# A change to a kernel

A Trainium2 kernel in raw Bass. Each change is traced through the code before it is run; then its result is given, and at the end why.

## The inputs

From the reference program:

~~~python
kernel_name = 'mk_gnn_preln_d2_gnn_r8_32da44'
~~~

The reference program's inputs, by name, type and shape:

~~~text
x: float32 [6250, 64]
src: int32 [200000]
dst: int32 [200000]
edge_attr_64: float32 [200000, 64]
L0_gnn_W: float32 [64, 64]
L0_gnn_b: float32 [64]
L1_gnn_msg_W1: float32 [192, 64]
L1_gnn_msg_b1: float32 [64]
L1_gnn_msg_W2: float32 [64, 64]
L1_gnn_msg_b2: float32 [64]
L1_gnn_upd_W1: float32 [128, 64]
L1_gnn_upd_b1: float32 [64]
L1_gnn_upd_W2: float32 [64, 64]
L1_gnn_upd_b2: float32 [64]
~~~

## The kernel

This version passes the check below. Parts that the changes do not touch are left out, as marked.

~~~python
import concourse.bass as bass
from concourse import mybir
from concourse.alu_op_type import AluOpType as ALU
from contextlib import ExitStack
def gnn_two_layers(nc: bass.Bass, x, src, dst, edge_x, l0_w, l0_b, msg_w1, msg_b1, msg_w2, msg_b2,
                   upd_w1, upd_b1, upd_w2, upd_b2, out):
    f32, i32, bf16, fp16 = mybir.dt.float32, mybir.dt.int32, mybir.dt.bfloat16, mybir.dt.float16
    ACT = mybir.ActivationFunctionType
    AX = mybir.AxisListType.X
    N, D = x.shape
    E = src.shape[0]
    P = 128
    NB = 50
    NP = NB * P
    NFULL, NREST = N // P, N % P
    T = 8
    SB = T * P
    NSB = -(-E // SB)
    U = 4
    NIT = NSB // U
    assert NSB % U == 0 and NP >= N + 64
    CH = -(-E // (P * P))
    COLS = CH * P
    W = 64
    PASSES = -(-N // W)
    HI = 50
    LN_EPS = 1e-5
    SLOTS = 8
    HS = -(-N // P)
    KEYS = HS * SLOTS
    BT = P // SLOTS
    NPART = 3
    BW = 2 * W
    MB, MS = 22, 16
    NMIX = 3
    MBR, MSR = 6, 4
    NCB = NMIX * MB + MBR
    S0 = NCB * BT // T
    assert S0 + NMIX * MS + MSR == NSB and MS % U == 0 and MSR % U == 0 and MB % 2 == 0 and MBR % 2 == 0
    ADDS = MB + MS
    OWN = 7
    OWN_AT = (3, 13)
    assert NMIX * len(OWN_AT) * OWN < NB <= (NMIX * len(OWN_AT) + 1) * OWN + OWN
    NCHUNK = -(-NB // T)
    QUAD_BANK = (0, 1, 6, 7)
    NWT = 15
    PT = 3
    PG = T - PT
    CAP = D
    BINS = 10
    BLK = 5
    BIN_NODES = BLK * P
    CHUNKS = BINS * CAP // P
    SLOTS_G = CHUNKS * P
    NPT = NSB * PT
    GE = PT * P
    ROUNDS = GE // CAP
    CENTRE = ROUNDS // 2 * SLOTS_G
    FAR = 8192.0
    MISSED = 1024.0
    SPLIT = 4 * P
    SPREAD_BANK = (5, 6)
    PICK_BANK = (7, 6, 5)
    PACK_BANK = 7
    NPICK = len(PICK_BANK)
    LEAD = 4
    NCODE = -(-NPT // P)
    RT = 42
    RG = RT // PT
    NR = NPT // RT
    MARK = 512.0
    assert BINS * BLK == NB and CHUNKS == 5 and GE < MARK and ROUNDS * SLOTS_G // 2 <= 2048
    assert NR * RT == NPT and NR % 2 == 0 and RT * BINS <= 512 and NSB % 2 == 0 and LEAD <= U
    src_dram = nc.dram_tensor("src_by_tile", (P, COLS), i32, kind="Internal").ap()
    g_dram = nc.dram_tensor("g_rows", (NP, D), f32, kind="Internal").ap()
    a_dram = nc.dram_tensor("a_rows", (NP, D), f32, kind="Internal").ap()
    b_dram = nc.dram_tensor("b_rows", (NP, D), f32, kind="Internal").ap()
    cnt_dram = nc.dram_tensor("count_by_node", (NB, P), f32, kind="Internal").ap()
    code_dram = nc.dram_tensor("slot_code", (NPT, P), fp16, kind="Internal").ap()
    def wide(ap, axis, n):
        shape = list(ap.shape)
        shape[axis] = n
        return ap.broadcast_to(shape)
    ctx = ExitStack()
    with ctx:
        def sb(name, shape, dt=f32):
            return ctx.enter_context(nc.sbuf_tensor(name, shape, dt))
        def sem(name):
            return ctx.enter_context(nc.semaphore(name))
# ... lines 90 to 138 left out
        X = sb("X", [P, NB, D])
        H = sb("H", [P, NB + 1, D])
        Y = sb("Y", [P, NB, D])
        Z = sb("Z", [P, NB, D])
# ... lines 143 to 160 left out
        wb = sb("wb", [P, U, D])
        eoT = sb("eoT", [P, 2, T, P])
# ... lines 163 to 175 left out
        chunk_cur = sb("chunk_cur", [P, 2, PT, CHUNKS], fp16)
# ... lines 177 to 209 left out
        rank_oh = y_flat[:, 0:o].bitcast(fp16).rearrange("p (a t s) -> p a t s", a=2, t=PT)
        slot_col = y_flat[:, o:o + CHUNKS].bitcast(fp16).rearrange("p (a c) -> p a c", a=2)
# ... lines 212 to 215 left out
        C_USED = -(-(o + CHUNKS * NPART * D) // (T * D))
# ... lines 217 to 222 left out
        psum = ctx.enter_context(nc.psum_tensor("psum", [P, 8, 512], f32))
# ... lines 224 to 286 left out
        acc_add = [sem(f"acc_add{l}") for l in range(3)]
# ... lines 288 to 322 left out
        packed_copied = sem("packed_copied")
        slot_src_done = sem("slot_src_done")
        slot_src_copied = sem("slot_src_copied")
        pick_ready = sem("pick_ready")
        picked = sem("picked")
        picked_copied = sem("picked_copied")
# ... lines 329 to 334 left out
        E_ROWS = E // P - (CH - 1) * P
        E_REST = E - (E // P) * P
        src_v, dst_v = (t[0:(CH - 1) * P * P].rearrange("(c q e) -> q c e", q=P, e=P) for t in (src, dst))
        TAIL = E // P * P
        def ahead(i, k, a):
            return i + (k + a) // U, (k + a) % U
        def at(i, k, a):
            j = k + a
            if isinstance(i, int):
                s = i * U + j
                return (s // U, s % U) if 0 <= s < NSB else None
            return i + j // U, j % U
        def opening(i, k):
            return isinstance(i, int) and i * U + k < 2
        def for_stages(eng, step):
            for k in range(-LEAD, 0):
                step(0, k)
            with eng.Fori(0, NIT - 1) as i:
                for k in range(U):
                    step(i, k)
            for k in range(U):
                step(NIT - 1, k)
        def for_superblocks(eng, step):
            with eng.Fori(0, NIT - 1) as i:
                for k in range(U):
                    step(i, k, False)
            for k in range(U):
                step(NIT - 1, k, True)
        def mixed_bodies(eng, step):
            for j in range(MB):
                step(0, j, body)
            with eng.Fori(1, NMIX) as i:
                for j in range(MB):
                    step(i, j, body)
            for j in range(MBR):
                step(NMIX, j, last_body)
        def gathered_at(j, steps, count):
            q = -(-j * count // steps)
            return q if -(-(j + 1) * count // steps) > q else None
        def order_of_adds(steps, count):
            at = [gathered_at(j, steps, count) for j in range(steps)]
            place_gathered, place_counted, n = [], [], 0
            for j in range(steps):
                if j and at[j - 1] is not None:
                    place_gathered.append(n)
                    n += 1
                place_counted.append(n)
                n += 1
            assert n == steps + count
            return at, place_gathered, place_counted
# ... lines 385 to 387 left out
        def _(sp):
            sp.wait_ge(s_pad, 1)
            for n, (view, t) in enumerate(((dst_v, dst), (src_v, src))):
# ... lines 391 to 397 left out
                if n == 0:
# ... lines 399 to 413 left out
                    for k in range(U):
                        sp.dma_start(wb[0:D, k, :], msg_w1[2 * D:3 * D, :]).then_inc(s_wc, 16)
            sp.wait_ge(s_srci, 1)
            sp.dma_start(src_dram, srci[:, :]).then_inc(s_srcd, 16)
# ... lines 418 to 442 left out
            def load_codes(r, s, k):
                sp.wait_ge(from_slot_ready, r * NSB + s + 1)
                sp.dma_start(code_row[:, k % 2, :].rearrange("p (t e) -> p t e", e=P),
                             wide(code_dram[bass.ds(s * PT, PT), :].rearrange("(a t) e -> a t e", a=1), 0, P)
                             ).then_inc(code_in[k % 2], 16)
            def load_indices(s, k):
                sp.dma_start(idx[:, k, 0:PG], src_dram[:, bass.ds(s * T, PG)]).then_inc(idx_in[1][k], 16)
            def load_edges(s, k, tiles=T, rest=None):
                if rest is None:
                    for half in range(2):
                        sp.dma_start(eo[:, k, half * 4:half * 4 + 4, 0:D],
                                     edge_x[bass.ds(s * SB + half * 4 * P, 4 * P), :].rearrange("(t p) d -> p t d", p=P)
                                     ).then_inc(e_in[k], 16)
                else:
                    sp.dma_start(eo[:, k, 0:tiles, 0:D],
                                 edge_x[s * SB:s * SB + tiles * P, :].rearrange("(t p) d -> p t d", p=P)).then_inc(e_in[k], 16)
                    sp.dma_start(eo[0:rest, k, tiles, 0:D], edge_x[s * SB + tiles * P:E, :]).then_inc(e_in[k], 16)
            def load_window(s, k):
                b0 = sp.value_load(base_i[0:1, bass.ds(s, 1)], min_val=0, max_val=NP - W)
                sp.dma_start(wb[D:2 * D, k, :], b_dram[bass.ds(b0, W), :]).then_inc(b_in[k], 16)
            def load_superblock(r, i, k, tiles=T, rest=None):
                s = i * U + k
                n = r * NSB + s
                if not (isinstance(i, int) and s + 1 >= NSB):
                    sp.wait_ge(added, n + 2)
                    load_indices(s + 1, (k + 1) % U)
                if not (isinstance(i, int) and s == 0):
                    sp.wait_ge(summed[1], n + 1)
                    load_edges(s, k, tiles, rest)
                load_window(s, k)
                load_codes(r, s, k)
# ... lines 474 to 515 left out
        def _(pool):
# ... lines 517 to 543 left out
            def link(ins):
                steps[0] += 1
                ins.then_inc(s_pool, 1)
                pool.wait_ge(s_pool, steps[0])
# ... lines 548 to 559 left out
            G = nc.gpsimd
# ... lines 561 to 591 left out
            def gather(ring, k, visit, table):
                pool.wait_ge(idx_in[ring][k], 16 * visit)
                pool.sem_inc(s_turn, 1)
                for t in range(PG if ring == 1 else T):
                    pool.indirect_dma_start(out=rows[:, k, t, :], out_offset=None, in_=table,
                                            in_offset=bass.IndirectOffsetOnAxis(ap=idx[:, k, t:t + 1], axis=0)
                                            ).then_inc(gathered[ring][k], 16)
            def gather_passes(ring, count, slots, used, table):
                pool.sem_inc(counts_reset[ring], 1)
                with pool.Fori(0, count) as r:
                    with pool.Fori(0, NIT) as i:
                        for k in slots:
                            gather(ring, k, r * NIT + i + 1, table)
                    pool.wait_ge(used, (r + 1) * NSB + U)
                    pool.sem_inc(s_turn, 1)
                    pool.inc_swdge_sem([gathered[ring][k] for k in slots],
                                       [16 * (PG if ring == 1 else T) * NIT for k in slots], mode="sub")
                    pool.sem_inc(counts_reset[ring], 1)
# ... lines 610 to 633 left out
        def _(dve):
            chain = [0]
            def link(ins):
                chain[0] += 1
                ins.then_inc(s_v, 1)
                dve.wait_ge(s_v, chain[0])
            V = nc.vector
# ... lines 641 to 661 left out
            def count_bad(t, ap, limit, op, valid=None):
                link(V.tensor_scalar(t, ap, limit, None, op))
                if valid is not None:
                    link(V.scalar_tensor_tensor(t, valid, 0.0, t, ALU.is_ge, ALU.mult))
                link(V.tensor_reduce(general[:, :], t, AX, ALU.add))
                link(V.tensor_tensor(bad[:, :], bad[:, :], general[:, :], ALU.add))
# ... lines 668 to 724 left out
            NBT = NSB * T // BT
# ... lines 726 to 781 left out
            def bc(t):
                return wide(t[:, :].rearrange("p (b d) -> p b d", d=1), 2, D)
            def layer_norm_relu(n):
                link(V.tensor_reduce(s1[:, :], X[:, :, :], AX, ALU.add))
                link(V.tensor_scalar(mean[:, :], s1[:, :], 1.0 / D, None, ALU.mult))
                link(V.tensor_tensor(Y[:, :, :], X[:, :, :], bc(mean), ALU.subtract))
                link(V.tensor_tensor(Z[:, :, :], Y[:, :, :], Y[:, :, :], ALU.mult))
                V.tensor_reduce(s2[:, :], Z[:, :, :], AX, ALU.add).then_inc(s_var[n], 1)
                dve.wait_ge(s_std[n], 1)
                link(V.reciprocal(rstd[:, :], std[:, :]))
                V.scalar_tensor_tensor(H[:, 1:NB + 1, :], Y[:, :, :], 0.0, bc(rstd), ALU.max, ALU.mult).then_inc(s_hready[n], 1)
            def edge_pass_setup(r, layer):
                link_r(V.tensor_scalar(pass_tmp[:, :], base_pass[:, :], general[:, :], None, ALU.mult))
                link_r(V.scalar_tensor_tensor(base[:, :], base_fast[:, :], fast[:, :], pass_tmp[:, :], ALU.mult, ALU.add))
                link_r(V.tensor_copy(base_i[:, :], base[0:1, :]))
                link_r(V.tensor_scalar(base_pass[:, :], base_pass[:, :], float(W), None, ALU.add))
                base3 = wide(base[:, :].rearrange("p (s t) -> p s t", t=1), 2, T)
                V.tensor_tensor(rel[:, :, :], dst3, base3, ALU.subtract).then_inc(s_pass[layer], 1)
                dve.wait_ge(s_pass[layer], r + 1)
                dve.sem_inc(s_turn, 1)
            s_setup = [None]
            def link_r(ins):
                n, r, s, per = s_setup[0]
                s_setup[0] = (n + 1, r, s, per)
                ins.then_inc(s, 1)
                dve.wait_ge(s, r * per + n + 1)
            def window_onehots(s, out_slot):
                return V.tensor_tensor(out_slot, wide(iota_w.rearrange("p (t c) -> p t c", t=1), 1, T),
                                       wide(rel2[:, bass.ds(s * T, T)].rearrange("p (t c) -> p t c", c=1), 2, W), ALU.is_equal)
# ... lines 811 to 836 left out
            def count_onehots(i, j, g):
                tile = i * MB * BT + j * BT + g * T
                dve.wait_ge(counted, tile + T)
                V.tensor_tensor(one_lo[:, g, :, :], digit[:, :, :],
                                wide(src_lo[:, bass.ds(tile, T)].rearrange("p (c t) -> p c t", c=1), 1, P), ALU.is_equal)
                for t in range(T):
                    V.tensor_scalar(keys[:, g * T + t, :], key_digit[:, :], key_of[:, bass.ds(tile + t, 1)], None,
                                    ALU.is_equal).then_inc(key_ready, 1)
            def slot_sums(i, j):
                V.tensor_scalar(slot_oh[:, j % 2, :], iota_bw[:, :], slot_node[:, bass.ds(i * MB + j - 2, 1)], None, ALU.is_equal)
                dve.wait_ge(multiplied, i * MB + j + 1)
                V.tensor_reduce(part[:, j % 2, :], psum[:, 4 + j % 2, 0:NPART * D].rearrange("p (k d) -> p d k", d=D), AX,
                                ALU.add).then_inc(part_ready, 1)
            def add_counted(i, j, b0, place_):
                dve.wait_ge(placed, i * MB + j - 1)
                dve.wait_ge(acc_add[0], i * ADDS + place_ + 1)
                V.tensor_tensor(acc[0:D, bass.ds(b0, BW)], acc[0:D, bass.ds(b0, BW)], psum[0:D, 6, 0:BW],
                                ALU.add).then_inc(acc_add[0], 1)
            def own_terms(chunk, step, after):
                blocks = slice(chunk * OWN, min(NB, chunk * OWN + OWN)) if isinstance(chunk, int) else bass.ds(chunk * OWN, OWN)
                n = blocks.stop - blocks.start if isinstance(chunk, int) else OWN
                if after is not None:
                    dve.wait_ge(s_own, after)
                if step < 2:
                    per = wide(dis[:, blocks].rearrange("p (b d) -> p b d", d=1), 2, D) if step == 0 else (
                        wide(b_l0[:, :].rearrange("p (b d) -> p b d", b=1), 1, n))
                    V.tensor_tensor(Y[:, blocks, :], Y[:, blocks, :], per, (ALU.mult, ALU.add)[step]).then_inc(s_own, 1)
                else:
                    held = H[:, 1:NB + 1, :]
                    V.tensor_tensor(X[:, blocks, :], X[:, blocks, :], held[:, blocks, :], ALU.add).then_inc(s_own, 1)
            def mixed_step(i, j, order):
# ... lines 868 to 889 left out
                if came is not None:
                    dve.wait_ge(summed[0], i * MS + came + U + 1)
                    dve.wait_ge(acc_add[0], i * ADDS + place_gathered[came] + 1)
                    V.tensor_tensor(acc[0:D, bass.ds(g0, W)], acc[0:D, bass.ds(g0, W)], psum[0:D, 7, 0:W],
                                    ALU.add).then_inc(acc_add[0], 1)
                if started:
                    add_counted(i, j, b0, place_counted[j])
                else:
                    dve.wait_ge(acc_add[0], place_counted[j] + 1)
                    dve.sem_inc(acc_add[0], 1)
            dve.wait_ge(s_acc0, 2)
# ... lines 901 to 904 left out
            for j in range(2):
                b0 = dve.value_load(base_i[0:1, (NCB + j - 2) * 2:(NCB + j - 2) * 2 + 1], min_val=0, max_val=NP - BW)
                slot_sums(NMIX, MBR + j)
                add_counted(NMIX, MBR + j, b0, MBR + MSR + j)
            dve.wait_ge(acc_add[0], NMIX * ADDS + MBR + MSR + 3)
            def all_gathered_passes():
                with dve.Fori(0, passes) as r:
                    s_setup[0] = (0, r, s_pdone[2], 4)
                    edge_pass_setup(r, 2)
                    def onehots_of(i, k):
                        dve.wait_ge(summed[2], r * NSB + i * U + k + 1)
                        window_onehots(i * U + k, onehot0[:, k]).then_inc(onehot[2], 1)
                    def step(i, k, last):
                        n = r * NSB + i * U + k
                        b0 = dve.value_load(base_i[0:1, bass.ds(i * U + k, 1)], min_val=0, max_val=NP - W)
                        if not last or k + 3 < U:
                            onehots_of(*ahead(i, k, 3))
                        dve.wait_ge(acc_add[2], n + 2)
                        dve.wait_ge(summed[2], n + U + 1)
                        V.tensor_tensor(acc[0:D, bass.ds(b0, W)], acc[0:D, bass.ds(b0, W)], psum[0:D, 6 + k % 2, 0:W],
                                        ALU.add).then_inc(acc_add[2], 1)
                    for k in range(3):
                        onehots_of(0, k)
                    for_superblocks(dve, step)
                dve.wait_ge(acc_add[2], passes * NSB + 2)
                dve.sem_inc(s_turn, 1)
            def message_pass_setup(done):
# ... lines 932 to 948 left out
                rel_pe = rel[:, :, PG:T]
                V.tensor_tensor(rel_pe, rel_pe, pe_far.rearrange("p (s t) -> p s t", t=PT), ALU.add).then_inc(s_pass[1], 1)
            def message_passes():
                with dve.Fori(0, passes1) as r:
                    def onehots_of(i, k):
                        dve.wait_ge(summed[1], r * NSB + i * U + k + 1)
                        window_onehots(i * U + k, eo[:, k, :, D:2 * D]).then_inc(onehot[1], 1)
                    def ranks_of(i, k):
                        s = i * U + k
                        V.tensor_tensor(rank_oh[:, k % 2, :, :], wide(digit16[:, 0:P].rearrange("p (t c) -> p t c", t=1), 1, PT),
                                        wide(pe_slot[:, bass.ds(s * PT, PT)].rearrange("p (t c) -> p t c", c=1), 2, P),
                                        ALU.is_equal).then_inc(ranked, 1)
                    def copy_packed(i, k):
                        dve.wait_ge(packed, r * NSB + i * U + k + 1)
                        V.tensor_copy(slot_col[:, k % 2, :], psum[:, PACK_BANK, 0:CHUNKS]).then_inc(packed_copied, 1)
                    def picks(i, k):
                        n = r * NSB + i * U + k
                        if not opening(i, k):
                            dve.wait_ge(picked, NPICK * (n - 1))
                        dve.wait_ge(slot_src_copied, 2 * n + 2)
                        for h in range(BLK):
                            ins = V.tensor_scalar(pick[:, k % 2, h, :], slot_src[:, k % 2, :], node_cmp[:, h:h + 1], None,
                                                  ALU.is_equal)
                        ins.then_inc(pick_ready, 1)
                    def slots_to_edges(i, k):
                        n = r * NSB + i * U + k
                        dve.wait_ge(code_in[k % 2], 16 * code_visit(i, k))
                        if not opening(i, k):
                            dve.wait_ge(returned, n - 1)
                        for c in range(CHUNKS):
                            ins = V.tensor_scalar(from_slot[:, k % 2, c, :], code_row[:, k % 2, :], slot_cmp[:, c:c + 1], None,
                                                  ALU.is_equal)
                        ins.then_inc(from_slot_ready, 1)
                    def code_visit(i, k):
                        return r * (NSB // 2) + i * (U // 2) + k // 2 + 1
                    def add_rows(i, k):
                        n = r * NSB + i * U + k
                        dve.wait_ge(gathered[1][k], 16 * PG * (i + 1))
                        dve.wait_ge(returned, n + 1)
                        V.tensor_tensor(msg[:, k % 2, 0:PG, :], psum[:, 2 + k % 2, 0:PG * D].rearrange("p (t d) -> p t d", d=D),
                                        rows[:, k, 0:PG, :], ALU.add).then_inc(added, 1)
                    def add_sums(i, k):
                        n = r * NSB + i * U + k
                        b0 = dve.value_load(base_i[0:1, bass.ds(i * U + k, 1)], min_val=0, max_val=NP - W)
                        dve.wait_ge(acc_add[1], n + 1)
                        dve.wait_ge(summed[1], n + U + 1)
                        V.tensor_tensor(acc[:, bass.ds(b0, W)], acc[:, bass.ds(b0, W)], psum[:, 4, 0:W],
                                        ALU.add).then_inc(acc_add[1], 1)
                    def step(i, k):
                        if isinstance(i, int) and i == 0 and k == -2:
                            dve.wait_ge(s_bd, 16 * NCHUNK)
                        if isinstance(i, int) and i == 0 and k == -1:
                            dve.wait_ge(counts_reset[1], r + 1)
                            dve.sem_inc(s_turn, 1)
                        for work_, ahead_ in ((onehots_of, 3), (ranks_of, 4), (add_rows, 1), (slots_to_edges, 2), (picks, 3),
                                              (copy_packed, 4), (add_sums, 0)):
                            to = at(i, k, ahead_)
                            if to is not None:
                                work_(*to)
                    for_stages(dve, step)
                    s_setup[0] = (0, r, s_pdone[1], 12)
                    message_pass_setup(link_r)
                    dve.wait_ge(s_pass[1], r + 2)
                    dve.sem_inc(s_turn, 1)
                dve.wait_ge(acc_add[1], passes1 * NSB + 1)
                dve.sem_inc(s_turn, 1)
            with dve.If(passes > 1):
                all_gathered_passes()
# ... lines 1017 to 1024 left out
            def chunk(c):
                return slice(c * T, min(NB, c * T + T))
            def per_node(t, c):
                m = chunk(c).stop - chunk(c).start
                return wide(t[:, chunk(c)].rearrange("p (b d) -> p b d", d=1), 2, D)
            def scale_sums(c):
                dve.wait_ge(s_stT, c + 1)
                for b in range(chunk(c).start, chunk(c).stop):
                    ins = V.scalar_tensor_tensor(Z[:, b, :], psum[:, c % 4, (b % T) * D:(b % T + 1) * D], dis[:, b:b + 1],
                                                 Y[:, b, :], ALU.mult, ALU.add)
                ins.then_inc(s_gelu_in, 1)
            def centre(c):
                cols = chunk(c)
                dve.wait_ge(s_gelu, c + 1)
                link(V.tensor_tensor(X[:, cols, :], X[:, cols, :], Z[:, cols, :], ALU.add))
                link(V.tensor_reduce(s1[:, cols], X[:, cols, :], AX, ALU.add))
                V.scalar_tensor_tensor(Y[:, cols, :], per_node(s1, c), -1.0 / D, X[:, cols, :], ALU.mult, ALU.add
                                       ).then_inc(s_centred, 1)
            def variance(c):
                cols = chunk(c)
                dve.wait_ge(s_square, c + 1)
                V.tensor_reduce(s2[:, cols], Z[:, cols, :], AX, ALU.add).then_inc(s_var[1], 1)
# ... lines 1047 to 1053 left out
            rel_pe = rel[:, :, PG:T]
            V.tensor_tensor(rel_pe, rel_pe, pe_far.rearrange("p (s t) -> p s t", t=PT), ALU.add).then_inc(s_pass[1], 1)
            dve.wait_ge(s_std[1], 1)
            dve.wait_ge(s_centred, NCHUNK)
            link(V.reciprocal(rstd[:, :], std[:, :]))
            def normalise(c):
                cols = chunk(c)
                V.scalar_tensor_tensor(H[:, cols.start + 1:cols.stop + 1, :], Y[:, cols, :], 0.0, per_node(rstd, c), ALU.max, ALU.mult
                                       ).then_inc(s_hready[1], 1)
            def target_rows(c):
                cols = chunk(c)
                m = cols.stop - cols.start
                dve.wait_ge(s_ac, c + 1)
                j = 2 + 2 * (c % 2)
                ps3 = psum[:, j:j + 2, :].rearrange("p a (b d) -> p (a b) d", d=2 * D)[:, 0:m, :]
                b1 = wide(b_msg1[:, :].rearrange("p (b d) -> p b d", b=1), 1, m)
                V.tensor_tensor(Z[:, cols, :], ps3[:, :, D:2 * D], b1, ALU.add).then_inc(s_bc, 1)
            def split_rows(c, part_no):
                cols = chunk(c)
                dve.wait_ge(s_hi if part_no == 1 else s_mid, c + 1)
                of = Y[:, cols, :] if part_no == 1 else split_rest[:, cols, :]
                ins = V.tensor_tensor(split_rest[:, cols, :], of, atab[:, cols, part_no - 1, :], ALU.subtract)
                if part_no == 1:
                    ins.then_inc(s_split_v, 1)
                else:
                    link(ins)
                    V.tensor_copy(atab[:, cols, 2, :], split_rest[:, cols, :]).then_inc(s_tab3, 1)
# ... lines 1081 to 1103 left out
        def _(act):
            act.wait_ge(s_const, 12)
            def sqrt_var(n):
                act.wait_ge(s_var[n], 1)
                nc.scalar.activation(std[:, :], s2[:, :], ACT.Sqrt, bias=eps_t[:, :], scale=1.0 / D).then_inc(s_std[n], 1)
# ... lines 1109 to 1112 left out
            for half in (slice(0, D), slice(D, 2 * D)):
                nc.scalar.activation(w_msg2T[:, half], psum[0:D, 7, 0:D], ACT.Copy).then_inc(s_wTc, 1)
            act.wait_ge(s_wT, 2)
            for half in (slice(0, D), slice(D, 2 * D)):
                nc.scalar.activation(w_agg[:, half], psum[:, 7, 128:128 + D], ACT.Copy).then_inc(s_wTc, 1)
                nc.scalar.activation(w_node[0:1, half], psum[0:1, 7, 256:256 + D], ACT.Copy).then_inc(s_wTc, 1)
            nc.scalar.activation(w_out[:, :], w_upd2[:, :], ACT.Copy, scale=0.5).then_inc(s_wTc, 1)
            act.wait_ge(s_codeT, 1)
# ... lines 1121 to 1125 left out
            def evacuate(i, j, order):
                act.wait_ge(multiplied, i * MB + j + 1)
                for t in range(BT):
                    act.wait_ge(counted, i * MB * BT + j * BT + t + 1 + BT)
                    nc.scalar.activation(counts[:, j % 2, :, t * SLOTS:(t + 1) * SLOTS],
                                         psum[:, t % 4, 0:KEYS].rearrange("p (h m) -> p h m", m=SLOTS), ACT.Copy
                                         ).then_inc(evacuated, 1)
            mixed_bodies(act, evacuate)
            def chunk(c):
                return slice(c * T, min(NB, c * T + T))
# ... lines 1136 to 1144 left out
            def copy_quad(q):
                act.wait_ge(s_quad, q + 1)
                m = min(4, NB - q * 4)
                nc.scalar.activation(hT[D:2 * D, q * 4 * P:(q * 4 + m) * P], psum[D:2 * D, QUAD_BANK[q % 4], 0:m * P], ACT.Copy
                                     ).then_inc(s_quadc, 1)
            def middle_part(c):
                act.wait_ge(s_split_v, c + 1)
                nc.scalar.activation(atab[:, chunk(c), 1, :], split_rest[:, chunk(c), :], ACT.Copy).then_inc(s_mid, 1)
            NQUAD = -(-NB // 4)
# ... lines 1154 to 1171 left out
            with act.Fori(0, passes1) as r:
                def hold_chunks(i, k):
                    n = r * NSB + i * U + k
                    if not opening(i, k):
                        act.wait_ge(packed, n - 1)
                    nc.scalar.activation(chunk_cur[:, k % 2, :, :], chunk_src[:, bass.ds((i * U + k) * PT, PT), :], ACT.Copy
                                         ).then_inc(chunk_held, 1)
                def copy_transposed(i, k):
                    n = r * NSB + i * U + k
                    if not opening(i, k):
                        act.wait_ge(returned, n - 1)
                    for h in range(2):
                        act.wait_ge(transposed, 2 * n + h + 1)
                        nc.scalar.activation(eoT[:, k % 2, h * 4:h * 4 + 4, :],
                                             psum[:, h, :].rearrange("p (t e) -> p t e", e=P), ACT.Copy).then_inc(eoT_ready, 1)
                def copy_slot_src(i, k):
                    n = r * NSB + i * U + k
                    if not opening(i, k):
                        act.wait_ge(pick_ready, n - 1)
                    for part_no, cols in enumerate((slice(0, SPLIT), slice(SPLIT, SLOTS_G))):
                        act.wait_ge(slot_src_done, 2 * n + part_no + 1)
                        nc.scalar.activation(slot_src[:, k % 2, cols], psum[:, SPREAD_BANK[part_no], 0:cols.stop - cols.start],
                                             ACT.Copy).then_inc(slot_src_copied, 1)
                def relu(i, k):
                    n = r * NSB + i * U + k
                    act.wait_ge(added, n + 1 + U)
                    nc.scalar.activation(msg[:, k % 2, 0:PG, :], msg[:, k % 2, 0:PG, :], ACT.Relu).then_inc(relu_done, 1)
                    nc.scalar.activation(msg[:, k % 2, PG:T, :],
                                         psum[:, 2 + k % 2, PG * D:T * D].rearrange("p (t d) -> p t d", d=D), ACT.Relu
                                         ).then_inc(relu_done, 1)
                def copy_picked(i, k):
                    n = r * NSB + i * U + k
                    if not opening(i, k):
                        act.wait_ge(returned, n - 1)
                    for u in range(NPICK):
                        m = min(2, CHUNKS - 2 * u)
                        act.wait_ge(picked, NPICK * n + u + 1)
                        nc.scalar.activation(picked_rows[:, k % 2, 2 * u:2 * u + m, :],
                                             psum[:, PICK_BANK[u], 0:m * NPART * D].rearrange("p (c d) -> p c d", c=m), ACT.Copy
                                             ).then_inc(picked_copied, 1)
                def step(i, k):
                    for work_, ahead_ in ((hold_chunks, 4), (copy_transposed, 2), (copy_slot_src, 3), (relu, 1), (copy_picked, 2)):
                        to = at(i, k, ahead_)
                        if to is not None:
                            work_(*to)
                for_stages(act, step)
            act.wait_ge(s_wt, NWT * 16)
            for c in range(0, NP, 512):
                m = min(512, NP - c)
                q = c // 512
                act.wait_ge(s_u2, q + 1)
                nc.scalar.activation(acc[:, c:c + m], psum[:, q % 4, 0:m], ACT.Relu, bias=b_upd1[:, :]).then_inc(s_u2c, 1)
        @block.tensor
        def _(pe):
            TT = nc.tensor
            pe.wait_ge(s_const, 12)
            def index_transposes(n):
                pe.wait_ge(s_rawf, n + 1)
                for c in range(CH):
                    ins = TT.transpose(psum[:, c // 4, (c % 4) * P:(c % 4 + 1) * P], rawf[:, c, :], ident[:, :])
                    if c % 4 == 3 or c == CH - 1:
                        ins.then_inc(s_tabT, 1)
# ... lines 1234 to 1238 left out
            ins.then_inc(s_tile0, 1)
            TT.matmul(psum[:, 5, 0:NSB], first_row[:, :], dstf[:, 0:NSB * T:T], start=True, stop=True).then_inc(s_tile0, 1)
            for q in range(T):
                ins = TT.matmul(psum[:, 5, 256 + q * CH:256 + (q + 1) * CH], expand[:, q, :], rawf[:, :, 0], start=True, stop=True)
            ins.then_inc(s_slots, 1)
            index_transposes(1)
            pe.wait_ge(s_bad, 1)
            TT.matmul(psum[:, 6, 0:1], ones[:, :], bad[:, :], start=True, stop=True).then_inc(s_badp, 1)
            pe.wait_ge(s_mode, 1)
            passes = pe.value_load(passes_i[0:1, 0:1], min_val=1, max_val=PASSES)
            NHALF = NSB * T // BT // 2
            for half in range(2):
                pe.wait_ge(s_edgeslot, half + 1)
                for b in range(NHALF):
                    col = 128 + half * NHALF + b
# ... lines 1254 to 1261 left out
            with pe.If(passes > 1):
# ... lines 1263 to 1270 left out
                TT.matmul(psum[:, 4, 0:HI], zeros[:, :], zeros[:, 0:HI], start=False, stop=True)
            TT.matmul(psum[:, 7, 0:1], ones[:, :], bad[:, :], start=True, stop=True).then_inc(s_hist, 1)
            pe.wait_ge(s_dis, 1)
            TT.transpose(psum[0:NB, 7, 0:P], cnt[:, :], ident[:, :]).then_inc(s_hist, 1)
# ... lines 1275 to 1312 left out
            TT.matmul(psum[:, 7, 128:128 + D], w_msg2T[:, :], w_upd1[:, :], start=True, stop=True)
            TT.matmul(psum[0:1, 7, 256:256 + D], b_msg2[:, :], w_upd1[:, :], start=True, stop=True).then_inc(s_wT, 1)
            pe.wait_ge(s_wTc, 7)
            pe.wait_ge(s_code, 1)
            TT.matmul(psum[:, 4, 0:1], ones[:, :], far_max[:, :], start=True, stop=True).then_inc(s_crowd, 1)
            for q in range(NCODE):
                m = min(P, NPT - q * P)
# ... lines 1320 to 1327 left out
            def multiply(i, j, q, of):
                if q == 0:
                    pe.wait_ge(evacuated, (i * MB + j) * BT + 4)
                    pe.wait_ge(part_ready, i * MB + j)
                for h in range(q * HS // of, (q + 1) * HS // of):
                    ins = TT.matmul(psum[:, 4 + (j + 1) % 2, 0:NPART * D], counts[:, (j + 1) % 2, h, :],
                                    gtab[:, h, :, :].rearrange("p k d -> p (k d)"), start=(h == 0), stop=(h == HS - 1))
                if q == of - 1:
                    ins.then_inc(multiplied, 1)
            def place(i, j, added_by):
                pe.wait_ge(part_ready, i * MB + j + 1)
                if not isinstance(i, int) or i * MB + j >= 3:
                    pe.wait_ge(acc_add[0], i * ADDS + added_by)
                TT.matmul(psum[0:D, 6, 0:BW], part[:, j % 2, :], slot_oh[:, j % 2, :], start=True, stop=True).then_inc(placed, 1)
            def sum_gathered(i, k, place_gathered):
                pe.wait_ge(onehot[0], i * MS + k + 1)
                pe.wait_ge(gathered[0][k % U], 16 * T * (i * (MS // U) + k // U + 1))
                if k >= 1:
                    pe.wait_ge(acc_add[0], i * ADDS + place_gathered[k - 1] + 2)
                elif not (isinstance(i, int) and i == 0):
                    pe.wait_ge(acc_add[0], i * ADDS + (body[1][MS - 1] + 2 - ADDS))
                for t in range(T):
                    ins = TT.matmul(psum[0:D, 7, 0:W], rows[:, k % U, t, :], onehot0[:, k % U, t, :],
                                    start=(t == 0), stop=(t == T - 1))
                ins.then_inc(summed[0], 1)
            def mixed_step(i, j, order):
                at, place_gathered, place_counted = order
                first = isinstance(i, int) and i * MB + j
                for t in range(BT):
# ... lines 1357 to 1359 left out
                    TT.matmul(psum[:, t % 4, 0:KEYS], one_lo[:, t // T, :, t % T], keys[:, t, :],
                              start=True, stop=True).then_inc(counted, 1)
                    if t >= 2 and (not isinstance(i, int) or first >= 1):
                        multiply(i, j, t - 2, BT - 2)
# ... lines 1364 to 1371 left out
            with pe.If(passes > 1):
                pe.sem_inc(summed[2], U)
                pe.sem_inc(acc_add[2], 2)
                with pe.Fori(0, passes) as r:
                    pe.wait_ge(counts_reset[2], r + 1)
                    pe.sem_inc(s_turn, 1)
                    with pe.Fori(0, NIT) as i:
                        for k in range(U):
                            n = r * NSB + i * U + k
                            pe.wait_ge(onehot[2], n + 1)
                            pe.wait_ge(gathered[2][k], 16 * T * (i + 1))
                            pe.wait_ge(acc_add[2], n + 1)
                            for t in range(T):
                                ins = TT.matmul(psum[0:D, 6 + k % 2, 0:W], rows[:, k, t, :], onehot0[:, k, t, :],
# ... lines 1386 to 1395 left out
            NQUAD = -(-NB // 4)
            def transpose_quad(q):
                if q == 0:
                    pe.wait_ge(s_gelu_in, NCHUNK)
                if q >= 4:
                    pe.wait_ge(s_quadc, q - 3)
                pe.wait_ge(s_hready[1], q // 2 + 1)
                for b in range(4 * q, min(NB, 4 * q + 4)):
                    ins = TT.transpose(psum[:, QUAD_BANK[q % 4], (b % 4) * P:(b % 4 + 1) * P],
                                       H[:, b:b + 2, :].rearrange("p b d -> p (b d)"), ident[:, :])
                ins.then_inc(s_quad, 1)
            def source_and_target_rows(c):
                pe.wait_ge(s_quadc, min(NQUAD, 2 * c + 2))
                if c >= 2:
                    pe.wait_ge(s_ac, c - 1)
                    pe.wait_ge(s_bc, c - 1)
                for b in range(c * T, min(NB, c * T + T)):
                    j = 2 + 2 * (c % 2) + (b % T) // 4
                    ins = TT.matmul(psum[:, j, (b % 4) * 2 * D:(b % 4 + 1) * 2 * D], hT[:, b * P:(b + 1) * P], w_ab[:, :],
                                    start=True, stop=True)
                ins.then_inc(s_ab, 1)
# ... lines 1417 to 1432 left out
            passes1 = pe.value_load(passes1_i[0:1, 0:1], min_val=1, max_val=PASSES * ROUNDS)
            with pe.Fori(0, passes1) as r:
                def transpose_edges(i, k):
                    n = r * NSB + i * U + k
                    pe.wait_ge(onehot[1], n + 1)
                    pe.wait_ge(e_in[k], 32 * (r * NIT + i + 1))
                    for h in range(2):
                        if not (isinstance(i, int) and i * U + k == 0):
                            pe.wait_ge(eoT_ready, 2 * n - 1 + h)
                        for t in range(h * 4, h * 4 + 4):
                            ins = TT.transpose(psum[:, h, (t % 4) * P:(t % 4 + 1) * P], eo[:, k, t, :], ident[:, :])
                        ins.then_inc(transposed, 1)
                def edge_and_target_terms(k, t, alone):
                    for half in (0, D):
                        ins = TT.matmul(psum[half:half + D, 2 + k % 2, t * D:(t + 1) * D], eoT[:, k % 2, t, half:half + D],
                                        wb[:, k, :], start=True, stop=alone)
                    return ins
                def gathered_tiles(i, k):
                    n = r * NSB + i * U + k
                    pe.wait_ge(b_in[k], 16 * (r * NIT + i + 1))
                    for t in range(PG):
                        if t % 4 == 0:
                            pe.wait_ge(eoT_ready, 2 * n + t // 4 + 1)
                        edge_and_target_terms(k, t, True)
                def picked_tiles(i, k):
                    n = r * NSB + i * U + k
                    pe.wait_ge(from_slot_ready, n + 3)
                    pe.wait_ge(picked_copied, NPICK * (n + 1))
                    for t in range(PT):
                        edge_and_target_terms(k, PG + t, False)
                        to = psum[:, 2 + k % 2, (PG + t) * D:(PG + t + 1) * D]
                        for c in range(CHUNKS):
                            for h in range(NPART):
                                ins = TT.matmul(to, from_slot[:, k % 2, c, t * P:(t + 1) * P],
                                                picked_rows[:, k % 2, c, h * D:(h + 1) * D],
                                                start=False, stop=(c == CHUNKS - 1 and h == NPART - 1))
                    ins.then_inc(returned, 1)
                def sum_messages(i, k):
                    n = r * NSB + i * U + k
                    pe.wait_ge(relu_done, 2 * n + 2)
                    pe.wait_ge(acc_add[1], n + 1)
                    for t in range(T):
                        half = (t % 2) * D
                        ins = TT.matmul(psum[half:half + D, 4, 0:W], msg[:, k % 2, t, :], eo[:, k, t, D:2 * D],
                                        start=(t < 2), stop=(t >= T - 2))
                    ins.then_inc(summed[1], 1)
                def pack_slots(i, k):
                    n = r * NSB + i * U + k
                    pe.wait_ge(ranked, n + 1)
                    pe.wait_ge(chunk_held, n + 1)
                    if not opening(i, k):
                        pe.wait_ge(picked_copied, NPICK * (n - 2) + 1)
                    for t in range(PT):
                        ins = TT.matmul(psum[:, PACK_BANK, 0:CHUNKS], rank_oh[:, k % 2, t, :], chunk_cur[:, k % 2, t, :],
                                        start=(t == 0), stop=(t == PT - 1))
                    ins.then_inc(packed, 1)
                def spread_slot_src(i, k):
                    n = r * NSB + i * U + k
                    pe.wait_ge(packed_copied, n + 1)
                    if not opening(i, k):
                        pe.wait_ge(picked_copied, NPICK * (n - 1))
                    elif k == 1:
                        pe.wait_ge(slot_src_copied, 2 * n)
                    for part_no, chunks in enumerate((range(0, SPLIT // P), range(SPLIT // P, CHUNKS))):
                        for c in chunks:
                            ins = TT.matmul(psum[:, SPREAD_BANK[part_no], (c - chunks[0]) * P:(c - chunks[0] + 1) * P],
                                            wide(slot_col[:, k % 2, c:c + 1], 1, P), ident16[:, :], start=True, stop=True)
                        ins.then_inc(slot_src_done, 1)
                def pick_rows(i, k):
                    n = r * NSB + i * U + k
                    pe.wait_ge(pick_ready, n + 1)
                    for u in range(NPICK):
                        if u == 0:
                            pe.wait_ge(packed_copied, n + (2 if later(i, k, 1) else 1))
                        elif u == 1:
                            pe.wait_ge(slot_src_copied, 2 * n + (4 if later(i, k, 1) else 2))
                        for c in range(2 * u, min(2 * u + 2, CHUNKS)):
                            for h in range(BLK):
                                for half in range(2):
                                    ins = TT.matmul(psum[half * CAP:(half + 1) * CAP, PICK_BANK[u],
                                                         (c % 2) * NPART * D:(c % 2 + 1) * NPART * D],
                                                    pick[:, k % 2, h, c * P + half * CAP:c * P + (half + 1) * CAP],
                                                    atab[:, (2 * c + half) * BLK + h, :, :].rearrange("p k d -> p (k d)"),
                                                    start=(h == 0), stop=(h == BLK - 1))
                        ins.then_inc(picked, 1)
                def later(i, k, a):
                    return at(i, k, a) is not None
                def step(i, k):
                    for work_, ahead_ in ((gathered_tiles, 1), (picked_tiles, 1), (transpose_edges, 2), (spread_slot_src, 3),
                                          (pick_rows, 2), (pack_slots, 4), (sum_messages, 0)):
                        to = at(i, k, ahead_)
                        if to is not None:
                            work_(*to)
                pe.wait_ge(s_tab3, NCHUNK)
                for_stages(pe, step)
            pe.wait_ge(acc_add[1], passes1 * NSB + 1)
            pe.wait_ge(s_cntr, 16)
            HB = 512 // P
            def hidden(c):
                m = min(512, NP - c)
                q = c // 512
                if q >= 4:
                    pe.wait_ge(s_u2c, q - 3)
                TT.matmul(psum[:, q % 4, 0:m], w_node[:, :], hT[:, c:c + m], start=True, stop=False)
                TT.matmul(psum[:, q % 4, 0:m], w_agg[:, :], acc[:, c:c + m], start=False, stop=True).then_inc(s_u2, 1)
            def output(b):
                c = b // T
                if b % T == 0 and c >= 2:
                    pe.wait_ge(s_u3c, c - 1)
                if b % HB == 0:
                    pe.wait_ge(s_u2c, b // HB + 1)
                ins = TT.matmul(psum[:, 4 + c % 2, (b % T) * D:(b % T + 1) * D], acc[:, b * P:(b + 1) * P], w_out[:, :],
                                start=True, stop=True)
                if b % T == T - 1 or b == NB - 1:
                    ins.then_inc(s_u3, 1)
# ... lines 1548 to 1554 left out
_INS = ['x', 'src', 'dst', 'edge_attr_64', 'L0_gnn_W', 'L0_gnn_b', 'L1_gnn_msg_W1', 'L1_gnn_msg_b1', 'L1_gnn_msg_W2',
        'L1_gnn_msg_b2', 'L1_gnn_upd_W1', 'L1_gnn_upd_b1', 'L1_gnn_upd_W2', 'L1_gnn_upd_b2']
def kernel(**inputs):
# ... lines 1558 to 1563 left out
    for name in _INS:
        a = _np.ascontiguousarray(inputs[name])
        arrays[f"in_{name}_dram"] = a
        args.append(nc.dram_tensor(f"in_{name}_dram", a.shape, _mybir.dt.from_np(a.dtype), kind="ExternalInput").ap())
    args.append(nc.dram_tensor("out_0_dram", inputs['x'].shape, _mybir.dt.float32, kind="ExternalOutput").ap())
# ... lines 1569 to 1572 left out
~~~

## The check

Each version is built for the chip and then run in the instruction-level simulator with its race detector on. The run must end, and the outputs must be finite and agree with the reference within bounds. A version can fail by a data race, a semaphore race, a deadlock, NaN or inf, wrong values, a read of memory that it has not written, or a refusal by the build. The simulator fills memory that was never written with NaN and refuses most reads of bytes that still belong to an earlier tile. The race detector takes semaphore waits and drains, with what follows from them, as order. Queue order serves between TensorE's matmuls and transposes, except in the row-tile case below; on another engine it does not order a compute instruction's write after an earlier compute instruction's read, whatever the distance. It also counts as data races, when nothing orders them, two engines on one PSUM bank and 32-partition quadrant, reads included; two matmuls from different row tiles of one tiling mode into one bank and quadrant; and two Pool instructions in which different Q7 cores both read or both write the same 16 partitions, the cores being counted from each operand's start partition. A wait on an engine's compute instruction covers its earlier compute instructions. Most reads of SBUF or PSUM bytes last written under another tensor's name are refused, padding included.

## Change 1, to the kernel above

~~~diff
--- before.py
+++ after.py
@@ -61,7 +61,8 @@
     SPLIT = 4 * P
     SPREAD_BANK = (5, 6)
     PICK_BANK = (7, 6, 5)
-    PACK_BANK = 7
+    PACK_BANK = 4
+    PACK_COLS = slice(W, W + CHUNKS)
     NPICK = len(PICK_BANK)
     LEAD = 4
     NCODE = -(-NPT // P)
@@ -960,7 +961,7 @@
                                         ALU.is_equal).then_inc(ranked, 1)
                     def copy_packed(i, k):
                         dve.wait_ge(packed, r * NSB + i * U + k + 1)
-                        V.tensor_copy(slot_col[:, k % 2, :], psum[:, PACK_BANK, 0:CHUNKS]).then_inc(packed_copied, 1)
+                        V.tensor_copy(slot_col[:, k % 2, :], psum[:, PACK_BANK, PACK_COLS]).then_inc(packed_copied, 1)
                     def picks(i, k):
                         n = r * NSB + i * U + k
                         if not opening(i, k):
@@ -1000,8 +1001,8 @@
                         if isinstance(i, int) and i == 0 and k == -1:
                             dve.wait_ge(counts_reset[1], r + 1)
                             dve.sem_inc(s_turn, 1)
-                        for work_, ahead_ in ((onehots_of, 3), (ranks_of, 4), (add_rows, 1), (slots_to_edges, 2), (picks, 3),
-                                              (copy_packed, 4), (add_sums, 0)):
+                        for work_, ahead_ in ((add_rows, 0), (ranks_of, 4), (onehots_of, 3), (copy_packed, 4), (picks, 3),
+                                              (slots_to_edges, 2), (add_sums, 0)):
                             to = at(i, k, ahead_)
                             if to is not None:
                                 work_(*to)
@@ -1210,7 +1211,7 @@
                                              psum[:, PICK_BANK[u], 0:m * NPART * D].rearrange("p (c d) -> p c d", c=m), ACT.Copy
                                              ).then_inc(picked_copied, 1)
                 def step(i, k):
-                    for work_, ahead_ in ((hold_chunks, 4), (copy_transposed, 2), (copy_slot_src, 3), (relu, 1), (copy_picked, 2)):
+                    for work_, ahead_ in ((hold_chunks, 4), (copy_slot_src, 3), (relu, 0), (copy_transposed, 2), (copy_picked, 2)):
                         to = at(i, k, ahead_)
                         if to is not None:
                             work_(*to)
@@ -1442,35 +1443,33 @@
                         for t in range(h * 4, h * 4 + 4):
                             ins = TT.transpose(psum[:, h, (t % 4) * P:(t % 4 + 1) * P], eo[:, k, t, :], ident[:, :])
                         ins.then_inc(transposed, 1)
-                def edge_and_target_terms(k, t, alone):
-                    for half in (0, D):
-                        ins = TT.matmul(psum[half:half + D, 2 + k % 2, t * D:(t + 1) * D], eoT[:, k % 2, t, half:half + D],
-                                        wb[:, k, :], start=True, stop=alone)
-                    return ins
-                def gathered_tiles(i, k):
+                def edge_and_target_terms(i, k):
                     n = r * NSB + i * U + k
                     pe.wait_ge(b_in[k], 16 * (r * NIT + i + 1))
-                    for t in range(PG):
+                    for t in range(T):
                         if t % 4 == 0:
                             pe.wait_ge(eoT_ready, 2 * n + t // 4 + 1)
-                        edge_and_target_terms(k, t, True)
-                def picked_tiles(i, k):
+                        for half in (0, D):
+                            TT.matmul(psum[half:half + D, 2 + k % 2, t * D:(t + 1) * D], eoT[:, k % 2, t, half:half + D],
+                                      wb[:, k, :], start=(t == 0), stop=False)
+                def return_rows(i, k):
                     n = r * NSB + i * U + k
                     pe.wait_ge(from_slot_ready, n + 3)
                     pe.wait_ge(picked_copied, NPICK * (n + 1))
                     for t in range(PT):
-                        edge_and_target_terms(k, PG + t, False)
                         to = psum[:, 2 + k % 2, (PG + t) * D:(PG + t + 1) * D]
                         for c in range(CHUNKS):
                             for h in range(NPART):
                                 ins = TT.matmul(to, from_slot[:, k % 2, c, t * P:(t + 1) * P],
                                                 picked_rows[:, k % 2, c, h * D:(h + 1) * D],
-                                                start=False, stop=(c == CHUNKS - 1 and h == NPART - 1))
+                                                start=False, stop=(t == PT - 1 and c == CHUNKS - 1 and h == NPART - 1))
                     ins.then_inc(returned, 1)
                 def sum_messages(i, k):
                     n = r * NSB + i * U + k
                     pe.wait_ge(relu_done, 2 * n + 2)
                     pe.wait_ge(acc_add[1], n + 1)
+                    if later(i, k, LEAD):
+                        pe.wait_ge(packed_copied, n + LEAD + 1)
                     for t in range(T):
                         half = (t % 2) * D
                         ins = TT.matmul(psum[half:half + D, 4, 0:W], msg[:, k % 2, t, :], eo[:, k, t, D:2 * D],
@@ -1480,10 +1479,10 @@
                     n = r * NSB + i * U + k
                     pe.wait_ge(ranked, n + 1)
                     pe.wait_ge(chunk_held, n + 1)
-                    if not opening(i, k):
-                        pe.wait_ge(picked_copied, NPICK * (n - 2) + 1)
+                    if not isinstance(i, int) or i * U + k >= LEAD:
+                        pe.wait_ge(acc_add[1], n - LEAD + 1)
                     for t in range(PT):
-                        ins = TT.matmul(psum[:, PACK_BANK, 0:CHUNKS], rank_oh[:, k % 2, t, :], chunk_cur[:, k % 2, t, :],
+                        ins = TT.matmul(psum[:, PACK_BANK, PACK_COLS], rank_oh[:, k % 2, t, :], chunk_cur[:, k % 2, t, :],
                                         start=(t == 0), stop=(t == PT - 1))
                     ins.then_inc(packed, 1)
                 def spread_slot_src(i, k):
@@ -1502,8 +1501,8 @@
                     n = r * NSB + i * U + k
                     pe.wait_ge(pick_ready, n + 1)
                     for u in range(NPICK):
-                        if u == 0:
-                            pe.wait_ge(packed_copied, n + (2 if later(i, k, 1) else 1))
+                        if u == 0 and not (isinstance(i, int) and i * U + k == 0):
+                            pe.wait_ge(picked_copied, NPICK * (n - 1) + 1)
                         elif u == 1:
                             pe.wait_ge(slot_src_copied, 2 * n + (4 if later(i, k, 1) else 2))
                         for c in range(2 * u, min(2 * u + 2, CHUNKS)):
@@ -1518,8 +1517,8 @@
                 def later(i, k, a):
                     return at(i, k, a) is not None
                 def step(i, k):
-                    for work_, ahead_ in ((gathered_tiles, 1), (picked_tiles, 1), (transpose_edges, 2), (spread_slot_src, 3),
-                                          (pick_rows, 2), (pack_slots, 4), (sum_messages, 0)):
+                    for work_, ahead_ in ((spread_slot_src, 3), (transpose_edges, 2), (pack_slots, 4), (pick_rows, 2),
+                                          (sum_messages, 0), (edge_and_target_terms, 1), (return_rows, 1)):
                         to = at(i, k, ahead_)
                         if to is not None:
                             work_(*to)
~~~

### Trace

1. The hunks in order.
- Constants: `PACK_BANK` 7 -> 4, and `PACK_COLS` = columns 64:69.
- `copy_packed`: DVE reads those columns.
- DVE step order: `add_rows` goes from ahead 1 to ahead 0 and first. `copy_packed` moves before `picks`.
- ACT step order: `relu` goes from ahead 1 to 0, and `copy_transposed` moves behind it.
- PE `edge_and_target_terms` now does all 8 tiles of bank 2+k%2, with `start=(t == 0)`. `return_rows` only accumulates.
- `sum_messages` gains a wait on `packed_copied`.
- `pack_slots` swaps its `picked_copied` wait for `acc_add[1]`.
- `pick_rows` u=0 swaps `packed_copied` for `picked_copied >= NPICK*(n-1)+1`.
- PE step order: spread 3, transpose 2, pack 4, pick 2, sum 0, edge 1, return 1.

2. Constants. NCB = 3*22+6 = 72, S0 = 72*16/8 = 144, NSB = 144+48+4 = 196. D=64, PG=5, PT=3, NPICK=3. Below, s is a step and a pass runs s = -4..195.

3. Bank 4 between `pack_slots` and the DVE reads. The end wait `passes1 * NSB + 1` fixes the initial `acc_add[1]` at 1, so after add_sums(m) it is m+2. pack(n) waits for n-3, which is add_sums(n-5). At step s=10, pack(14) waits for 11, add_sums(9): the last reader of sums is done. Does pack(1) overwrite bank 4 while copy_packed(0) reads it? spread(0) is now first in step -3 and waits `packed_copied >= 1`, so no. The same wait covers every later pack. sum(10) waits `packed_copied >= 15`, which is copy_packed(14). The last pack, 195, is at s=191, and `later(191, 4)` holds, so sum(191) waits for it.

4. pack(0..3) have no `acc_add` wait. In a second pass, does add_sums(195) precede pack(0)? `ranked >= n + 1` is incremented by DVE after that add in program order, and a wait covers earlier instructions. In the first pass, the bank 4 readers are `target_rows` on DVE and printed ACT work before `hold_chunks`. `ranked` and `chunk_held` cover both engines. Closed.

5. Written bits. Do the start flags of pack and sum break each other in bank 4? Each group is issued whole: pack's three matmuls finish before sum's eight, and the sum is not resumed afterwards. The clear affects bits and not data, as the Trainium skill's PSUM page states, so the other group's columns keep their values. Closed.

6. Bank 2+k%2. At t=0, half 0 clears the bits of partitions 0-63, and half D those of 64-127, over the full bank. t=1..7 have `start=False`, meet clear bits, and overwrite. `return_rows` then writes columns 320:512 with bits set and accumulates. All 512 columns are written before the reads. Is the bank free? edge(s+1) follows sum(s), which waits `relu_done >= 2n+2`; relu itself waits for `added`. Readers of s-1 are done. Values hold.

7. Is there a cycle? At step s:
- DVE add_rows(s) needs return(s), from PE step s-1. ranks(s+4) needs only earlier work; onehots(s+3) needs sum(s-1).
- PE spread(s+3) needs copy_packed(s+3) from DVE step s-1 and copy_picked(s+1) from ACT step s-1. transpose(s+2) needs onehots(s+2), SP's edges (which wait sum(s-2)) and eoT(s+1). pack(s+4) needs ranks(s+4) and hold_chunks(s+4), both early in their steps.
- ACT copy_slot_src(s+3) needs spread(s+3). relu(s) needs add_rows(s). copy_transposed(s+2) needs return(s). copy_picked(s+2) needs pick(s+2), whose u=1 needs copy_slot_src(s+3), already issued.
- sum(s) needs relu(s) and copy_packed(s+4); DVE runs that copy before `picks`, and `picks` waits on copy_slot_src(s+3). return(s+1) needs copy_picked(s+1).
- SP load_indices(s+3) needs added(s-1), DVE step s-1.
No cycle appears.

8. SBUF double buffers. msg[s%2]: add_rows(s) waits return(s), issued after sum(s-1), so sum(s-2) has read. eoT: `returned >= n-1` covers edge(s). slot_col: copy_packed(n) waits pack(n), issued after spread(n-1). rank_oh: ranks(s+4) follows copy_packed(s+3), so pack(s+2) is done. chunk_cur: `packed >= n - 1`. picked_rows: `returned >= n - 1`. from_slot: the same. rows: the index load into a slot waits for `added`. All closed.

9. Bank 7 in `pick_rows`, u=0. pick(n) waits `picked_copied >= 3*(n-1)+1`. After copy_picked(m) the count is 3(m+1), so this value is the u=0 copy of n-1, the last reader of bank 7. For pick(0) of a later pass, return(195) of the pass before waited for all three copies. Closed for u=0.

10. Banks 6 and 5, u=1 and u=2. Which wait orders PE's write of pick(n) after ACT's copy_picked(n-1) of u=1, 2? In the old order, `picked_tiles(s+1)` stood before `pick_rows(s+2)` and waited `picked_copied >= NPICK * (n + 1)`, all copies of s+1. Now `return_rows(s+1)` stands after the pick, so that wait comes too late. In a middle trip, s=10, pick(12): spread(13) in the same step waits `picked_copied >= 3*12 = 36`, all of copy_picked(11). Closed there. At s=-1, pick(1): spread(2) waits for 3. Closed too.

11. The last trips. spread(s+3) exists only for s <= 192. At s=192, spread(195) waits 3*194 = 582, through copy_picked(193); pick(194) is safe. At s=193 `at` returns None for spread (196) and for pack (197). Then PE runs transpose(195) and pick(195), in first-pass numbers:
- transpose(195) waits `onehot` from DVE step 192 and `eoT_ready` for eoT(194), which ACT issued in step 192 before `copy_picked`.
- pick(195) waits `pick_ready >= 196`, DVE step 192; `picks` waits on `picked` and `slot_src_copied`, never on `picked_copied`.
- u=0 waits `picked_copied >= 3*194+1 = 583`: only the bank 7 copy of 194.
- u=1 waits `slot_src_copied >= 2*195+2 = 392`: copy_slot_src(195), ACT step 192, before copy_picked(194).
- u=2 has no wait.
So does anything order ACT's read of bank 6 (count 584) or bank 5 (585) before the PE write?

12. Earlier PE waits after pick(194): sum(192) on relu(192), before `copy_picked` in ACT step 192; edge(193) on eoT(193); return(193) on `picked_copied >= 582` and `from_slot_ready` for 193. DVE's `from_slot` and `added` work waits on `returned` or `gathered`. No path reaches counts 584 or 585. return(194), which waits for 585, is issued after pick(195) in step 193.

13. The colliding pair: `copy_picked(194)` u=1 on ACT reads psum[:, 6, 0:384], while pick(195) u=1 on PE writes bank 6 on all 128 partitions. Bank 5, u=2, is the same. Same bank and same quadrants on two engines with no order, on the last trips of every pass.

14. Forecast: no stall, bits and values hold, and the new bank 4 sharing is closed. The fault met is the unordered ACT read against the PE write in banks 6 and 5 at pick(195). The missing order does not depend on the schedule, so a data race report is expected.

Verdict before the run: it fails with a data race (chance of passing: 6 in 100).

### Result

The version failed with a data race.

~~~text
PsumBankConflict: PSUM bank conflict (core 0): PE WRITE(psum) and the earlier Activation READ(psum) both use PSUM bank 6, partitions 0-31, and nothing orders them: the earlier instruction is Activation instruction #3160 and engine PE is only synchronized with Activation instructions through #3159.
Prior Instruction I-11817 : ACT Activation wait:S[picked]>=R[Activation_tmp_11814] out=[dt.bfloat16@Y_set+2444:[[6400, 128], [1, 384]]] in=[dt.float32@psum_set+3072:[[4096, 128], [1, 384]], 0, 1, 0] func=ActivationFunctionType.Copy  update:S[picked_copied]++1
Current Instruction I-20422 :  PE Matmult wait:S[slot_src_copied]>=R[PE_tmp_20419] out=[dt.float32@psum_set+3072:[[4096, 64], [1, 192]]] in=[dt.bfloat16@edge_index_set+3840:[[9984, 128], [1, 192]], dt.bfloat16@H_set+3456:[[6528, 128], [1, 64]]] start_tensor_calc=True stop_tensor_calc=False tile_size=(128, 64) tile_position=(0, 0) 
~~~

## Trying a fix

Steps 11 to 13 found this. ACT #3160, the bank 6 read, is `copy_picked(194)` at u=1, count 584; PE's wait for 583 reaches only #3159. The PE write is `pick_rows(195)` at u=1. The patch gives each u its own copy wait, bank 5 included.

~~~diff
--- before.py
+++ after.py
@@ -1502,7 +1502,7 @@
                     pe.wait_ge(pick_ready, n + 1)
                     for u in range(NPICK):
-                        if u == 0 and not (isinstance(i, int) and i * U + k == 0):
-                            pe.wait_ge(picked_copied, NPICK * (n - 1) + 1)
-                        elif u == 1:
+                        if not (isinstance(i, int) and i * U + k == 0):
+                            pe.wait_ge(picked_copied, NPICK * (n - 1) + u + 1)
+                        if u == 1:
                             pe.wait_ge(slot_src_copied, 2 * n + (4 if later(i, k, 1) else 2))
                         for c in range(2 * u, min(2 * u + 2, CHUNKS)):
~~~

The waits for `pick_rows(195)` become 583, 584 and 585, so each bank's ACT read precedes its PE write. `copy_picked(n - 1)` belongs to the ACT step before and needs only `return_rows(n - 3)` and `pick_rows(n - 1)`, both issued earlier, so no cycle forms. Step 0 keeps its exemption, since `return_rows(195)` of the pass before waited for all copies. The remaining risk is a hidden fault in the shared bank 4 or in left-out lines. Chance of passing: 85 in 100.

The patched version passed the check.

The pass confirms that the order missing at pick(195) was the fault, and the patch cures it, bank 5 included; it was not run on a chip. It gives up no part of the change: up to pick(194), `spread_slot_src` already waits for those copies. Two slips in the forecast: the exempt "Step 0" is pick(0), issued at step -2, and "needs only" omits ACT's earlier queue, such as `copy_slot_src(n)`, whose `spread_slot_src(n)` is also issued earlier.

## Why change 1 failed

The deciding rule, in the check and the Trainium skill's PSUM page, is that two engines on one bank and quadrant need an order. In the passing kernel `picked_tiles(194)` stood before `pick_rows(195)`, and its `NPICK * (n + 1)` = 585 covered all three copies; the change moved that wait behind the pick. The chip does not arbitrate: an overlap raises `PSUM_COLLISION` and spoils the read, and an early write replaces unread rows.

The trace in hindsight. The forecast before the first run was right, by the real cause. Steps 10 to 13 decided it and hold: the message confirms bank 6 and does not name bank 5, which rests on the same count. Step 4 names "printed ACT work" among the readers of bank 4, but no printed ACT line before the loop reads that bank. Any such read is in the lines left out, and the wait on `chunk_held` would cover it, since the ACT instruction that signals it comes later in ACT's program order. The patched version keeps the bank 4 sharing, the single start flag and the new step orders, so its pass supports the conclusions of steps 3 to 9 in the simulator.

To carry over. When a software-pipelined step order is changed, list the waits that a moved stage gave to the stages after it, and recount them in the last trips, where another stage that supplies the same order may have no instance left.
